# Transformer layer with routed experts, complex-decay recurrence, and attention

A Trainium2 kernel in raw Bass, and a series of changes to it. Each change is traced through the code, then its result is given.

The kernel handles 16 sequences of 256 tokens as 32 tiles of 128 tokens, in two halves of 16 tiles. The vector engine normalises the tokens and picks four of 32 experts for each one. The tensor engine counts ranks in PSUM banks 6 and 7, and gpsimd scatters token rows into the DRAM buffers `slot_rows`, which the sync queue fills with zeros beforehand and later loads in groups of four tiles for the expert matmuls. A recurrence driven by `phz`, a shared expert, an attention stage and a second set of eight experts follow. Each engine has its own program; named semaphores order the engines and the DMAs, and `Chain.link` makes an engine wait for its own last instruction.

## The inputs

The reference program's inputs, by name, type and shape:

~~~text
L0_attn_x: float32 [16, 256, 128]
L0_attn_phazor: float32 [128, 2]
L0_attn_phazor_init: float32 [128, 2]
L0_attn_last_conv_re: float32 [128]
L0_attn_last_conv_im: float32 [128]
L0_ffn_router_w: float32 [128, 32]
L0_ffn_w_gate: float32 [32, 128, 96]
L0_ffn_w_up: float32 [32, 128, 96]
L0_ffn_w_down: float32 [32, 96, 128]
L0_ffn_sh_gate: float32 [128, 256]
L0_ffn_sh_up: float32 [128, 256]
L0_ffn_sh_down: float32 [256, 128]
L0_ffn_sh_gate_w: float32 [128, 1]
L1_attn_wq: float32 [128, 128]
L1_attn_bq: float32 [128]
L1_attn_wk: float32 [128, 128]
L1_attn_bk: float32 [128]
L1_attn_wv: float32 [128, 128]
L1_attn_bv: float32 [128]
L1_ffn_w_gate: float32 [8, 128]
L1_ffn_w_fc: float32 [8, 64, 128]
L1_ffn_w_proj: float32 [8, 128, 64]
~~~

## The kernel

This version passes the check below. Parts that the changes do not touch are left out, as marked.

~~~python
from contextlib import ExitStack
import concourse.bass as bass
from concourse import mybir
ALU = mybir.AluOpType
ACT = mybir.ActivationFunctionType
AX = mybir.AxisListType
F32 = mybir.dt.float32
BF16 = mybir.dt.bfloat16
I32 = mybir.dt.int32
U32 = mybir.dt.uint32
P = 128
SEQ = 256
NSEQ = 16
NT = NSEQ * SEQ // P
GT = 4
NG = NT // GT
GW = GT * P
E0, I0, TOP0 = 32, 96, 4
ISH = 256
E1, I1 = 8, 64
CH1 = E1 * I1 // P
NH = 2
HT = NT // NH
ST = -(-(HT * P * TOP0 + E0 * (P - 1)) // P // GT) * GT
SG = ST // GT
FSEQ = NSEQ // 2
VW = P + 1
NORM_AT = {-1: 3, 4: 4, 6: 5, 8: 6, 10: 7}
BATCHES = ((0, 2), (2, 2), (4, 1), (5, 1), (6, 1), (7, 1))
BT = 8
EARLY = 2
EPS = 1e-5
FIRST = 2
SCALE = float(P) ** -0.5
class Chain:
    def __init__(self, eng, sem):
        self.eng, self.sem, self.n, self.base = eng, sem, 0, 0
    def mark(self, ins):
        self.n += 1
        ins.then_inc(self.sem, 1)
        return self.base + self.n
    def after(self, mark):
        self.eng.wait_ge(self.sem, mark)
    def link(self, ins):
        self.after(self.mark(ins))
    def link_beside(self, step, count):
        done = [0]
        def link(ins):
            m = self.mark(ins)
            if done[0] < count:
                step(done[0])
                done[0] += 1
            self.after(m)
        return link
def turned(b):
    return NORM_AT.get(b)
def summed(b):
    for ahead in (2, 1):
        if b >= 0 and turned(b + ahead) is not None:
            return 2 * turned(b + ahead) + 2 - ahead
    return None
def gated(b):
    if b == -1:
        return 0
    for k, (first, count) in enumerate(BATCHES[1:], 1):
        if turned(b - 2) == first + count - 1:
            return k
    return None
def batch_of(b):
    for k, (first, count) in enumerate(BATCHES):
        if first <= b // 2 < first + count:
            return k, b - 2 * first
def rsqrt_steps(nc, link, y, v, h):
    w = y.shape[-1]
    yi, vi, half, t = y.bitcast(I32), v.bitcast(I32), h[:, 0:w], h[:, w:2 * w]
    link(nc.vector.tensor_scalar(yi, vi, 1, None, ALU.logical_shift_right))
    nc.vector.tensor_scalar(half, v, -0.5, None, ALU.mult)
    link(nc.vector.tensor_scalar(yi, yi, -1.0, float(0x5F3759DF), ALU.mult, ALU.add))
    for _ in range(3):
        link(nc.vector.tensor_tensor(t, y, y, ALU.mult))
        link(nc.vector.tensor_tensor(t, t, half, ALU.mult))
        link(nc.vector.scalar_tensor_tensor(out=y, in0=t, scalar=1.5, in1=y, op0=ALU.add, op1=ALU.mult))
def build(nc, x, phazor, phazor_init, last_re, last_im, router_w, w_gate, w_up, w_down, sh_gate, sh_up,
          sh_down, sh_gate_w, wq, bq, wk, bk, wv, bv, w_gate1, w_fc, w_proj, out):
    slot_rows = [nc.dram_tensor(f"slot_rows{r}", [ST * P, P], F32, kind="Internal").ap() for r in range(NH)]
    expert_rows = [nc.dram_tensor(f"expert_rows{r}", [ST * P, P], F32, kind="Internal").ap() for r in range(NH)]
    slot_groups = [t.rearrange("(g p j) d -> g p (j d)", p=P, j=GT) for t in slot_rows]
    expert_groups = [t.rearrange("(g p j) d -> g p (j d)", p=P, j=GT) for t in expert_rows]
    x_rows = x.rearrange("b (t p) d -> p (b t) d", p=P)
    out_rows = out.rearrange("b (t p) d -> b p t d", p=P)
    ctx = ExitStack()
    with ctx:
        def sb(name, shape, dt=F32):
            return ctx.enter_context(nc.sbuf_tensor(name, shape, dt))
        def sem(name):
            return ctx.enter_context(nc.semaphore(name))
# ... lines 97 to 103 left out
        top_w = sb("top_w", [P, NT * TOP0])
        slot_of = sb("slot_of", [P, NT * TOP0], I32)
        tile_expert = sb("tile_expert", [1, NH * ST], I32)
        ident = sb("ident", [P, P])
        ones = sb("ones", [P, P])
# ... lines 109 to 125 left out
        ident_bf = sb("ident_bf", [P, P], BF16)
        zeros = sb("zeros", [P, 2048])
        iota_e = sb("iota_e", [P, E0])
        iota_t1 = sb("iota_t1", [P, SEQ])
# ... lines 130 to 211 left out
        ps = ctx.enter_context(nc.psum_tensor("ps", [P, 8, 512], F32))
        def bank(n, width=512):
            return ps[:, n, 0:width]
        x_in = [sem(f"x_in{g}") for g in range(NG)]
        phz_in = sem("phz_in")
        rw_in = sem("rw_in")
        w_in = sem("w_in")
        we_in = sem("we_in")
        zero_set = sem("zero_set")
        filled = [sem(f"filled{r}") for r in range(NH)]
        pool_c = sem("pool_c")
        sel_in = sem("sel_in")
# ... lines 224 to 230 left out
        xT_sb = sem("xT_sb")
        lg_ps = sem("lg_ps")
        lg_sb = sem("lg_sb")
        tw_in = sem("tw_in")
        tw_exp = sem("tw_exp")
        picked_ready = sem("picked_ready")
        rank_ps = sem("rank_ps")
        ex_ready = sem("ex_ready")
        exT_row = sem("exT_row")
        routed = sem("routed")
        slots_ready = sem("slots_ready")
        sent = [sem(f"sent{r}") for r in range(NH)]
        mag_ready = sem("mag_ready")
        tables = sem("tables")
        decay_ready = sem("decay_ready")
        exp_ready = sem("exp_ready")
        sh_ps = sem("sh_ps")
        sh_silu = sem("sh_silu")
        sh_gated = sem("sh_gated")
        sh_hid = sem("sh_hid")
        sh_dn = sem("sh_dn")
        sh_done = sem("sh_done")
        recurred = sem("recurred")
        s_ps = sem("s_ps")
        s_tok = sem("s_tok")
# ... lines 256 to 290 left out
        parts_zero = sem("parts_zero")
        d_p = sem("d_p")
        d_pT = sem("d_pT")
        d_pTs = sem("d_pTs")
        d_o = sem("d_o")
        d_os = sem("d_os")
        d_rden = sem("d_rden")
        d_moe = sem("d_moe")
        d_mth = sem("d_mth")
        d_fin = sem("d_fin")
        stored = [sem(f"stored{u}") for u in range(2)]
        N_W = 12
        N_FILL = 6
        RANKS_AFTER, IDS_AFTER = 2, 6
        N = NH * SG
        def half_starts(n):
            return n % SG == 0
        def half_ends(n):
            return n % SG == SG - 1
        def turned_s(n):
            b = EARLY - 1 + n // 2
            return b if n and n % 2 == 0 and b < NSEQ else None
        def norm_step(n):
            since = n - (NH * SG + 1 - 5 * FSEQ // 2)
            return (since // 5, since % 5) if since >= 0 else (0, -1)
        block = ctx.enter_context(nc.Block())
        @block.sync
        def _(sp):
            for t, (a, b, src) in enumerate(((0, 2, phazor), (2, 4, phazor_init),
                                             (4, 5, last_re.rearrange("(d a) -> d a", a=1)),
                                             (5, 6, last_im.rearrange("(d a) -> d a", a=1)))):
                sp.dma_start(phz[:, a:b], src).then_inc(phz_in, 16)
            for g in range(NG):
                sp.dma_start(x_tok[:, g * GT:(g + 1) * GT, :],
                             x_rows[:, g * GT:(g + 1) * GT, :]).then_inc(x_in[g], 16)
            sp.dma_start(rw[:, 0:E0], router_w).then_inc(rw_in, 16)
            sp.dma_start(rw[:, E0:E0 + 1], sh_gate_w).then_inc(rw_in, 16)
            n = 0
            for dst, src in (
                (raw_g1[:], w_gate1),
                (shg[:], sh_gate),
                (shu[:], sh_up),
                (shd[:], sh_down.rearrange("(c p) h -> p c h", p=P)),
                (raw1[:, 0, :], wq),
# ... lines 335 to 338 left out
                (bv_r[:], bv.rearrange("(a d) -> a d", a=1)),
                (raw_fc[:], w_fc.rearrange("(c e) i h -> (e i) c h", c=CH1)),
                (raw_pr[:], w_proj.rearrange("e h i -> h e i")),
            ):
                sp.dma_start(dst, src).then_inc(w_in, 16)
                n += 1
            assert n == N_W
            sp.wait_ge(pool_c, 7)
            for k in (1, 2):
                sp.dma_start(expert_sel[k * E1:(k + 1) * E1, :, :], expert_sel[0:E1, :, :]).then_inc(sel_in, 16)
            sp.wait_ge(zero_set, 1)
            for r in range(NH):
                flat = slot_rows[r].rearrange("(p c a n) d -> p c a (n d)", p=P, c=N_FILL, n=GT)
                for c in range(N_FILL):
                    sp.dma_start(flat[:, c, :, :], zeros[:, 0:GW].rearrange("p (a n) -> p a n", a=1)
                                 .to_broadcast([P, ST // GT // N_FILL, GW])).then_inc(filled[r], 16)
                if r == 0:
                    sp.dma_start(w_gu[:, :, 0:I0], w_gate.rearrange("e h i -> h e i")).then_inc(we_in, 16)
                    sp.dma_start(w_gu[:, :, I0:2 * I0], w_up.rearrange("e h i -> h e i")).then_inc(we_in, 16)
                    sp.dma_start(w_dn[:].rearrange("i (e h) -> i e h", e=E0),
                                 w_down.rearrange("e i h -> i e h")).then_inc(we_in, 16)
            def store(r, it, slot):
                sp.wait_ge(e_out, r * SG + it + 1)
                sp.dma_start(expert_groups[r][bass.ds(it, 1), :, :].rearrange("a p n -> (a p) n"),
                             eo[slot]).then_inc(e_stored[slot], 16)
            def load(r, it, slot):
                if not (isinstance(it, int) and it < 4 and r == 0):
                    sp.wait_ge(e_xT, r * SG + it - 4 + 1)
                sp.dma_start(rows[slot], slot_groups[r][bass.ds(it, 1), :, :]
                             .rearrange("a p n -> (a p) n")).then_inc(rows_in[slot], 16)
            LAG = 7
            for r in range(NH):
                if r:
                    for it in range(SG - LAG, SG):
                        store(r - 1, it, it % 4)
                sp.wait_ge(sent[r], 16 * HT * TOP0)
                for it in range(8):
                    load(r, it, it % 4)
                    if it >= LAG:
                        store(r, it - LAG, (it - LAG) % 4)
                with sp.Fori(2, SG // 4) as i:
                    for s in range(4):
                        load(r, i * 4 + s, s)
                        store(r, i * 4 + s - LAG, (s - LAG) % 4)
            def store_out(b, u):
                sp.wait_ge(d_fin, b + 1)
                sp.dma_start(out_rows[bass.ds(b, 1), :, :, :].rearrange("a p t d -> (a p) t d"),
                             fin[u]).then_inc(stored[u], 16)
            for it in range(SG - LAG, SG):
                store(NH - 1, it, it % 4)
            with sp.Fori(0, NSEQ // 2 - 1) as i:
                for u in range(2):
                    store_out(i * 2 + u, u)
            for u in range(2):
                store_out(NSEQ - 2 + u, u)
            for s in range(2):
                sp.wait_ge(stored[s], 16 * NSEQ // 2)
        @block.gpsimd
        def _(pool):
            chain = Chain(pool, pool_link)
            g = nc.gpsimd
            chain.link(g.memset(ident[:], 0.0))
            g.affine_select(out=ident[:], in_=ident[:], compare_op=ALU.not_equal, fill=1.0, base=0,
                            pattern=[[-1, P]], channel_multiplier=1).then_inc(pool_c, 1)
            pool.wait_ge(pool_c, 1)
            chain.link(g.memset(not_before[:], 0.0))
            g.affine_select(out=not_before[:], in_=not_before[:], compare_op=ALU.is_gt, fill=-1.0, base=0,
                            pattern=[[1, P]], channel_multiplier=-1).then_inc(pool_c, 1)
            g.iota(iota_e[:], [[1, E0]], base=0, channel_multiplier=0,
# ... lines 408 to 412 left out
            g.tensor_copy(ident_bf[:], ident[:]).then_inc(pool_c, 1)
            chain.link(g.memset(expert_sel[:], 1.0))
            chain.link(g.affine_select(out=expert_sel[:], in_=expert_sel[:], compare_op=ALU.is_ge, fill=0.0,
                                       base=0, pattern=[[P, CH1], [1, P]], channel_multiplier=-I1))
            g.affine_select(out=expert_sel[:], in_=expert_sel[:], compare_op=ALU.is_ge, fill=0.0,
                            base=I1 - 1, pattern=[[-P, CH1], [-1, P]], channel_multiplier=I1).then_inc(pool_c, 1)
            def scaled(dst, table, by):
                return g.tensor_scalar(dst, table, by, None, ALU.mult)
            def cmul(re, im, ar, ai, br, bi, t0, t1):
                scaled(re, ar, br)
                scaled(im, ai, br)
                scaled(t0, ai, bi)
                chain.link(scaled(t1, ar, bi))
                g.tensor_tensor(re, re, t0, ALU.subtract)
                return g.tensor_tensor(im, im, t1, ALU.add)
            pool.wait_ge(phz_in, 64)
            pool.wait_ge(mag_ready, 1)
            g.memset(trig[:, 0, 0:1], 1.0)
            g.memset(trig[:, 1, 0:1], 0.0)
            g.tensor_copy(trig[:, 0, 1:2], cs[:, 1:2])
            chain.link(g.tensor_copy(trig[:, 1, 1:2], cs[:, 2:3]))
            n = 1
            while n < SEQ:
                last = cmul(trig[:, 0, n + 1:2 * n + 1], trig[:, 1, n + 1:2 * n + 1],
                            trig[:, 0, 1:n + 1], trig[:, 1, 1:n + 1], trig[:, 0, n:n + 1], trig[:, 1, n:n + 1],
                            tab_tmp[:, 0:n], tab_tmp[:, n:2 * n])
                n *= 2
                if n < SEQ:
                    chain.link(last)
            last.then_inc(tables, 1)
            g.memset(gate_parts[:], 0.0).then_inc(parts_zero, 1)
            for r in range(NH):
                pool.wait_ge(filled[r], 16 * N_FILL)
                for t in range(HT):
                    if t in (0, FIRST):
                        pool.wait_ge(slots_ready, r * 2 + 1 + t // FIRST)
                    for k in range(TOP0):
                        n = (r * HT + t) * TOP0 + k
                        g.indirect_dma_start(
                            out=slot_rows[r], out_offset=bass.IndirectOffsetOnAxis(ap=slot_of[:, n:n + 1], axis=0),
                            in_=xn_tok[:, r * HT + t, :], in_offset=None).then_inc(sent[r], 16)
            for b in range(NSEQ):
                r = b // (NSEQ // NH)
                if b % (NSEQ // NH) == 0:
                    for u in range(4):
                        pool.wait_ge(e_stored[u], 16 * (r + 1) * SG // 4)
                if b >= 4:
                    pool.wait_ge(c_f, b - 3)
                for j in range(2 * TOP0):
                    n = b * 2 * TOP0 + j
# ... lines 463 to 466 left out
        def _(pe):
            pe.wait_ge(pool_c, 1)
            pe.wait_ge(rw_in, 32)
            def logits_of(it):
                pe.wait_ge(xT_sb, it + 1)
                if it >= 2:
                    pe.wait_ge(lg_sb, it - 1)
                for j in range(GT):
                    mm = pe.matmul(ps[:, 2 + it % 2, j * (E0 + 1):(j + 1) * (E0 + 1)],
                                   xnT[:, (it * GT + j) * P:(it * GT + j + 1) * P], rw[:], start=True, stop=True)
                mm.then_inc(lg_ps, 1)
            def ranks(r):
                pe.wait_ge(pool_c, 7)
                w = GT * E0
                for g in range(HT // GT):
                    pe.wait_ge(picked_ready, r * HT // GT + g + 1)
                    of = picked[:, g * GT * TOP0:(g + 1) * GT * TOP0, :].rearrange("p (t k) e -> p t k e", k=TOP0)
                    for to, rows_before in ((6, not_before), (7, ones_bf)):
                        for k in range(TOP0):
                            if to == 6:
                                into, chosen = ps[:, 6, g * w:(g + 1) * w], of[:, :, k, :]
                            else:
                                into = bank(7).rearrange("p (e t) -> p e t", t=HT)[:, :, g * GT:(g + 1) * GT]
                                chosen = of[:, :, k, :].rearrange("p t e -> p e t")
                            mm = pe.matmul(into, rows_before[:], chosen, start=(k == 0), stop=(k == TOP0 - 1))
                mm.then_inc(rank_ps, 1)
            def tile_ids(r):
                pe.wait_ge(ex_ready, r + 1)
                pe.transpose(ps[0:1, 7, 0:ST], tile_ex[0:ST, :], ident[0:ST, 0:ST]).then_inc(exT_row, 1)
            def turn_half(r):
                for it in range(r * NG // NH, (r + 1) * NG // NH):
                    pe.wait_ge(xn_ready, it + 1)
                    if it >= 2:
                        pe.wait_ge(xT_sb, it - 1)
                    for j in range(GT):
                        mm = pe.transpose(ps[:, it % 2, j * P:(j + 1) * P], xn_tok[:, it * GT + j, :], ident[:])
                    mm.then_inc(xT_ps, 1)
                    if it % (NG // NH):
                        logits_of(it - 1)
                logits_of((r + 1) * NG // NH - 1)
# ... lines 507 to 523 left out
            pe.matmul(ps[0:3, 5, P:2 * P], ones[0:1, 0:3], bv_r[:], start=True, stop=True)
            pe.matmul(ps[0:3, 5, 2 * P:2 * P + 1], bqk[:, 0:1].to_broadcast([P, 3]), bqk[:, 1:2], start=True,
                      stop=True).then_inc(wT_ps, 1)
            tile_ids(0)
# ... lines 528 to 548 left out
            def turn_s(b):
                pe.wait_ge(recurred, b + 1)
                if not (isinstance(b, int) and b == 0):
                    pe.wait_ge(s_tok, b)
                for j in range(2):
                    mm = pe.transpose(ps[:, 7, j * P:(j + 1) * P], s_rec[:, j * P:(j + 1) * P], ident[:])
                mm.then_inc(s_ps, 1)
            HS = NSEQ // NH
# ... lines 557 to 579 left out
            def ids(at):
                _, v = nc.values_load_multi_w_load_instructions(
                    tile_expert[0:1, bass.ds(at, GT)], engines=[mybir.EngineType.PE], min_val=0, max_val=E0 - 1,
                    skip_runtime_bounds_check_because="VectorE clamps the ids to E0 - 1")
                return v
            def rows_T(n, slot, fills, first=False):
                pe.wait_ge(rows_in[slot], fills * 16)
                if not first:
                    pe.wait_ge(e_xTs, n)
                for j in range(GT):
                    mm = pe.transpose(ps[:, 0, j * P:(j + 1) * P], rows[slot][:, j * P:(j + 1) * P], ident[:])
                mm.then_inc(e_xT, 1)
            def act_T(n, u, first=False):
                pe.wait_ge(e_act, n + 1)
                if not first:
                    pe.wait_ge(e_aTs, n)
                for j in range(GT):
                    mm = pe.transpose(ps[0:I0, 5, j * P:(j + 1) * P], act[u][:, j, :], ident[:])
                mm.then_inc(e_aT, 1)
# ... lines 599 to 616 left out
            def turn_xn(p):
                pe.wait_ge(c_xn, p + 1)
                for j in range(4):
                    mm = pe.transpose(ps[:, 7, j * P:(j + 1) * P], xn1[:, j, :], ident[:])
                mm.then_inc(c_xnT, 1)
            def gate_logits(p):
                pe.wait_ge(c_xn_kept, p + 1)
                for j in range(4):
                    mm = pe.matmul(ps[:, 7, 2 * SEQ - (4 - j) * E1:2 * SEQ - (3 - j) * E1],
                                   xn_tok[:, p * 4 + j, :], g1T[:], start=True, stop=True)
                return mm
            def turn_between(p):
                if p:
                    pe.wait_ge(c_lgs, p)
                turn_xn(p)
            def logits_between(p):
                gate_logits(p).then_inc(c_lg, 1)
            def start_half(n):
                rows_T(n, n % 4, n // 4 + 1, n == 0)
                rows_T(n + 1, (n + 1) % 4, (n + 1) // 4 + 1)
                gate_up(n, n % 2, ids(n * GT), n == 0)
# ... lines 638 to 674 left out
            def turn_gates(k):
                pe.wait_ge(d_gate, k + 1)
                for j in range(4 * BATCHES[k][1]):
                    mm = pe.matmul(ps[:, j // 4, (j % 4) * P:(j % 4 + 1) * P],
                                   gate_parts[:, j, :, :].rearrange("p a e -> p (a e)"), ident_bf[:],
                                   start=True, stop=True)
                mm.then_inc(d_gT, 1)
            pe.wait_ge(sel_in, 32)
            pe.wait_ge(biases, 2)
            def turned_rows(b):
                return xn_tok[:, b * 2:b * 2 + 2, :]
            def project(b):
                pe.wait_ge(c_xn_kept, b // 2 + 1)
                if b:
                    pe.wait_ge(d_nmx, b)
                pe.matmul(ps[:, 6, 0:SEQ], w1T[:, 0:P], turned_rows(b), start=True, stop=True).then_inc(d_qk, 1)
# ... lines 691 to 698 left out
            def scores(b):
                pe.wait_ge(d_qks, b + 1)
                for j in range(2):
                    mm = pe.matmul(ps[:, 6, j * SEQ:(j + 1) * SEQ], key_of[:, j * P:(j + 1) * P], turned_rows(b),
                                   start=True, stop=True)
                mm.then_inc(d_s, 1)
            def hidden_of(b):
                if b:
                    pe.wait_ge(d_hg, b)
                for c in range(CH1):
                    mm = pe.matmul(ps[:, 4 + c // 2, (c % 2) * SEQ:(c % 2 + 1) * SEQ], fcT[:, c, :], turned_rows(b),
                                   start=True, stop=True)
                mm.then_inc(d_h, 1)
# ... lines 712 to 720 left out
            def spread_gates(b, batch, place):
                pe.wait_ge(d_gTs, batch + 1)
                for c in range(CH1):
                    mm = pe.matmul(ps[:, c // 2, (c % 2) * SEQ:(c % 2 + 1) * SEQ], expert_sel[:, c, :],
                                   gT[batch % 2][:, place * SEQ:(place + 1) * SEQ], start=True, stop=True)
                mm.then_inc(d_gb, 1)
# ... lines 727 to 753 left out
                spread_gates(b, batch, place)
                if b + 1 < NSEQ:
                    scores(b + 1)
                if turned(b - 1) is not None:
                    pe.wait_ge(d_vs, b + 2)
                    turn_xn(turned(b - 1))
                output(b, u)
            expert_sum(NSEQ - 1, 1, False)
        @block.scalar
        def _(sc):
            a = nc.scalar
            chain = Chain(sc, act_link)
            sc.wait_ge(mag_ready, 1)
            sc.wait_ge(pool_c, 7)
            a.activation(cs[:, 4:5], cs[:, 3:4], ACT.Exp).then_inc(exp_ready, 1)
            a.activation(decay_t1[:], iota_t1[:], ACT.Exp, scale=cs[:, 3:4]).then_inc(exp_ready, 1)
            sc.wait_ge(exp_ready, 1)
            steps = iota_t1[:].rearrange("p (a t) -> p a t", a=1).to_broadcast([P, 2, SEQ])
            chain.link(a.activation(decay[:], steps, ACT.Identity, bias=cs[:, 4:5], scale=0.0))
            a.activation(decay[:, :, 0:1], steps[:, :, 0:1], ACT.Copy, scale=0.0).then_inc(decay_ready, 1)
            def copy_logits(it):
                sc.wait_ge(lg_ps, it + 1)
                a.copy(logits[:, it * GT:(it + 1) * GT, :].rearrange("p t e -> p (t e)"),
                       bank(2 + it % 2, GT * (E0 + 1))).then_inc(lg_sb, 1)
            def exp_top(r):
                sc.wait_ge(tw_in, r + 1)
                a.activation(tw[:], tw[:], ACT.Exp).then_inc(tw_exp, 1)
            def copy_half(r):
                for it in range(r * NG // NH, (r + 1) * NG // NH):
                    sc.wait_ge(xT_ps, it + 1)
                    a.copy(xnT[:, it * GW:(it + 1) * GW], bank(it % 2)).then_inc(xT_sb, 1)
                    if it % (NG // NH):
                        copy_logits(it - 1)
# ... lines 787 to 792 left out
            sc.wait_ge(wT_ps, 4)
            a.copy(w1T[:], bank(2, 2 * P + 2)).then_inc(wT_sb, 1)
            a.copy(fcT[:].rearrange("p a b -> p (a b)"), bank(3)).then_inc(wT_sb, 1)
            a.copy(prT[:].rearrange("p a b -> p (a b)"), bank(4)).then_inc(wT_sb, 1)
            a.copy(g1T[:], bank(5, E1))
            a.copy(bv_all, ps[0:3, 5, P:P + VW]).then_inc(wT_sb, 1)
            def stage_s(it, u):
                sc.wait_ge(sh_ps, it + 1)
                if it >= 2:
                    sc.wait_ge(sh_hid, it - 1)
                a.activation(hs_t[u][:].rearrange("p a t -> p (a t)"), bank(2 * u), ACT.Silu).then_inc(sh_silu, 1)
            def copy_s(b):
                sc.wait_ge(s_ps, b + 1)
                a.copy(xnT[:, bass.ds(b * SEQ, SEQ)], ps[:, 7, 0:SEQ]).then_inc(s_tok, 1)
# ... lines 807 to 814 left out
            def copy_xT(n, u):
                sc.wait_ge(e_xT, n + 1)
                if not (isinstance(n, int) and n < 2):
                    sc.wait_ge(e_gu, n - 1)
                a.copy(exT[u], bank(0)).then_inc(e_xTs, 1)
            def silu_gate(n, u):
                sc.wait_ge(e_gu, n + 1)
# ... lines 822 to 826 left out
            def copy_out(n, slot, rnd):
                sc.wait_ge(e_dn, n + 1)
                if not (isinstance(rnd, int) and rnd == 0):
                    sc.wait_ge(e_stored[slot], rnd * 16)
                a.copy(eo[slot], bank(6)).then_inc(e_out, 1)
            for r in range(NH):
                sc.wait_ge(filled[r], 16 * N_FILL)
            def copy_aT(n, u):
                sc.wait_ge(e_aT, n + 1)
                if not (isinstance(n, int) and n < 2):
                    sc.wait_ge(e_dn, n - 1)
                a.copy(actT[u][:], ps[0:I0, 5, :]).then_inc(e_aTs, 1)
            def silu_f(p):
                sc.wait_ge(c_f, 2 * p + 2)
                a.activation(f_act, f_sb, ACT.Silu).then_inc(c_fact, 1)
            def copy_xn(p):
                sc.wait_ge(c_xnT, p + 1)
                a.copy(xn_tok[:, bass.ds(p * 4, 4), :].rearrange("p a d -> p (a d)"), bank(7)).then_inc(c_xn_kept, 1)
            def copy_gate_logits(p):
                a.copy(lg1[:, bass.ds(p * 4, 4), :].rearrange("p a e -> p (a e)"),
                       ps[:, 7, 2 * SEQ - 4 * E1:2 * SEQ]).then_inc(c_lgs, 1)
            def logits_between(p, count):
                sc.wait_ge(c_lg, count)
                copy_gate_logits(p)
            def start_half(n):
                copy_xT(n, n % 2)
                copy_xT(n + 1, (n + 1) % 2)
                silu_gate(n, n % 2)
# ... lines 855 to 868 left out
            def tanh_gates(k):
                sc.wait_ge(d_gd, k + 1)
                a.activation(gth[:], gd[:], ACT.Tanh, scale=0.5).then_inc(d_gth, 1)
# ... lines 872 to 890 left out
            def tanh_f(p):
                sc.wait_ge(c_f, 2 * p + 2)
                a.activation(f_act, f_sb, ACT.Tanh, scale=0.5).then_inc(c_fact, 1)
            def tanh_moe(b, first):
                sc.wait_ge(d_moe, b + 1)
                if not first:
                    sc.wait_ge(d_fin, b)
                a.activation(mth[:], bank(3, SEQ), ACT.Tanh, scale=0.5).then_inc(d_mth, 1)
            def weigh_output(b, u):
                sc.wait_ge(d_rden, b + 1)
# ... lines 901 to 908 left out
            def shift_projected(b):
                sc.wait_ge(d_qk, b + 1)
                if b:
                    sc.wait_ge(d_s, b)
                a.activation(key_of, ps[:, 6, 0:SEQ], ACT.Identity, bias=w1T[:, 2 * P + 1:2 * P + 2],
                             scale=-SCALE).then_inc(d_qks, 1)
            def keep_values(b, u):
                sc.wait_ge(d_v, b + 1)
                if b >= 2:
                    sc.wait_ge(d_o, b - 1)
                a.copy(v_sb[u], ps[:, 7, 0:2 * VW].rearrange("p (a d) -> p a d", a=2)).then_inc(d_vs, 1)
            shift_projected(0)
            keep_values(0, 0)
            for b in range(NSEQ):
# ... lines 923 to 941 left out
                sc.wait_ge(d_pT, b + 1)
                a.copy(pT[:].rearrange("p a b -> p (a b)"), bank(2)).then_inc(d_pTs, 1)
                if turned(b - 2) is not None:
                    sc.wait_ge(d_v, b + 2)
# ... lines 946 to 959 left out
        def _(dve):
            v = nc.vector
            chain = Chain(dve, dve_link)
            link = chain.link
            v.memset(zeros[:, 0:GW], 0.0).then_inc(zero_set, 1)
            v.memset(ones_bf[:], 1.0)
            v.memset(ones[:], 1.0)
            link(v.memset(not_first, 1.0))
            link(v.memset(not_first[:, :, 0:1], 0.0))
            def row_stats(t):
                if t % GT == 0:
                    dve.wait_ge(x_in[t // GT], 16)
                return v.bn_stats(stats[:, t, :], x_tok[:, t, :])
            def norm0(r, beside=None):
                beside = beside or (lambda k: None)
                T0, T1 = r * HT, (r + 1) * HT
                for t in range(T0, T1):
                    last = row_stats(t)
                    if t % 4 == 3:
                        beside((t - T0) // 4)
                link(last)
                m, va, t = mean[:, T0:T1], var[:, T0:T1], rtmp[:, 0:HT]
                s = stats[:, T0:T1, :]
                link(v.tensor_tensor(t, s[:, :, 1], s[:, :, 4], ALU.subtract))
                v.tensor_tensor(va, s[:, :, 2], s[:, :, 5], ALU.add)
                v.tensor_tensor(m, s[:, :, 1], s[:, :, 4], ALU.add)
                link(v.tensor_tensor(t, t, t, ALU.mult))
                v.tensor_scalar(m, m, 0.5, None, ALU.mult)
                link(v.tensor_scalar(t, t, 0.25, EPS, ALU.mult, ALU.add))
                link(v.scalar_tensor_tensor(out=va, in0=va, scalar=1.0 / P, in1=t, op0=ALU.mult, op1=ALU.add))
                rsqrt_steps(nc, link, rstd[:, T0:T1], va, rtmp[:])
                for t in range(T0, T1):
                    last = v.tensor_scalar(xn_tok[:, t, :], x_tok[:, t, :], mean[:, t:t + 1], rstd[:, t:t + 1],
                                           ALU.subtract, ALU.mult)
                    if t % GT == GT - 1:
                        last.then_inc(xn_ready, 1)
                        beside(4 + (t - T0) // 4)
            def route(r, beside=None):
# ... lines 998 to 1000 left out
                pk4 = picked[:].rearrange("p (t k) e -> p t k e", k=TOP0)
                experts = iota_e[:].rearrange("p (a b e) -> p a b e", a=1, b=1).to_broadcast([P, GT, TOP0, E0])
                for g in range(HT // GT):
                    tiles = slice(g * GT, (g + 1) * GT)
                    dve.wait_ge(lg_sb, r * HT // GT + g + 1)
                    for t in range(g * GT, (g + 1) * GT):
                        last = v.max(top8[:, t, :], logits[:, T0 + t, 0:E0])
                    link(last)
                    for t in range(g * GT, (g + 1) * GT):
                        last = v.max_index(top8_i[:, t, :], top8[:, t, :], logits[:, T0 + t, 0:E0])
                    link(last)
                    if g == HT // GT - 1:
                        v.tensor_tensor(tw[:], top8[:, :, 0:TOP0], top8[:, :, 0:1].to_broadcast([P, HT, TOP0]),
                                        ALU.subtract).then_inc(tw_in, 1)
                    v.tensor_tensor(pk4[:, tiles, :, :], experts, top8_i[:, tiles, 0:TOP0]
                                    .rearrange("p t (k a) -> p t k a", a=1).to_broadcast([P, GT, TOP0, E0]),
                                    ALU.is_equal).then_inc(picked_ready, 1)
                    beside(g)
                dve.wait_ge(rank_ps, r + 1)
                link(v.tensor_tensor_scan(cum_em.rearrange("p e t -> p (e t)"), not_first.rearrange("p e t -> p (e t)"),
                                          bank(7), 0.0, ALU.mult, ALU.add))
                beside(4)
                link(v.tensor_scalar(cnt_i[:], cum_em[:, :, HT - 1], float(P - 1), None, ALU.add))
                link(v.tensor_scalar(cnt_i[:], cnt_i[:], 7, None, ALU.logical_shift_right))
                link(v.tensor_copy(tiles_e[:], cnt_i[:]))
                link(v.tensor_tensor_scan(tile_end[:], ones[:, 0:E0], tiles_e[:], 0.0, ALU.mult, ALU.add))
                link(v.tensor_tensor(tiles_e[:], tile_end[:], tiles_e[:], ALU.subtract))
                link(v.tensor_scalar(tiles_e[:], tiles_e[:], float(P), None, ALU.mult))
                for c, (a, b) in enumerate(((0, FIRST), (FIRST, HT))):
                    link(v.tensor_tensor(cum_em[:, :, a:b], cum_em[:, :, a:b], tiles_e[:]
                                         .rearrange("p (e a) -> p e a", a=1).to_broadcast([P, E0, b - a]), ALU.add))
                    link(v.tensor_tensor(pos[:, a:b, :], ps[:, 6, a * E0:b * E0].rearrange("p (t e) -> p t e", e=E0),
                                         cum_em[:, :, a:b].rearrange("p e t -> p t e"), ALU.add))
                    for k in range(TOP0):
                        last = v.tensor_tensor(oh4[:, a:b, k, :], pk4[:, a:b, k, :], pos[:, a:b, :], ALU.mult)
                    link(last)
                    beside(5 + 2 * c)
                    of = slice(a * TOP0, b * TOP0)
                    link(v.tensor_reduce(top_f[:, of], onehot[:, of, :], AX.X, ALU.add))
                    sl = slot_of[:, (T0 + a) * TOP0:(T0 + b) * TOP0]
                    link(v.tensor_copy(slot_i[:, of], top_f[:, of]))
                    v.tensor_scalar(sl, slot_i[:, of], 9, 9, ALU.logical_shift_right, ALU.logical_shift_left)
                    link(v.tensor_scalar(slot_a[:, of], slot_i[:, of], P - 1, 2, ALU.bitwise_and, ALU.logical_shift_left))
                    link(v.tensor_tensor(sl, sl, slot_a[:, of], ALU.add))
                    link(v.tensor_scalar(slot_a[:, of], slot_i[:, of], 7, GT - 1, ALU.logical_shift_right, ALU.bitwise_and))
                    v.tensor_tensor(sl, sl, slot_a[:, of], ALU.add).then_inc(slots_ready, 1)
                    if c == 0:
                        link(v.tensor_scalar(tile_cmp[0:ST, :], tile_end[0:ST, :], iota_p[0:ST, 0:1], None, ALU.is_le))
                        link(v.tensor_reduce(tile_ex[0:ST, :], tile_cmp[0:ST, :], AX.X, ALU.add))
                        v.tensor_scalar(tile_ex[0:ST, :], tile_ex[0:ST, :], float(E0 - 1), None, ALU.min).then_inc(ex_ready, 1)
                        beside(6)
                        dve.wait_ge(tw_exp, r + 1)
                        link(v.tensor_reduce(tsum[:], tw[:], AX.X, ALU.add))
                        link(v.reciprocal(tsum[:], tsum[:]))
                        v.tensor_tensor(top_w[:, T0 * TOP0:(T0 + HT) * TOP0].rearrange("p (t k) -> p t k", k=TOP0), tw[:],
                                        tsum[:].rearrange("p (t a) -> p t a", a=1).to_broadcast([P, HT, TOP0]), ALU.mult)
                dve.wait_ge(exT_row, r + 1)
                v.tensor_copy(tile_expert[:, r * ST:(r + 1) * ST], ps[0:1, 7, 0:ST]).then_inc(routed, 1)
            dve.wait_ge(phz_in, 64)
            link(v.tensor_tensor(cs[:, 9:10], phz[:, 1:2], phz[:, 1:2], ALU.mult))
            link(v.scalar_tensor_tensor(out=cs[:, 0:1], in0=phz[:, 0:1], scalar=phz[:, 0:1], in1=cs[:, 9:10],
                                        op0=ALU.mult, op1=ALU.add))
            rsqrt_steps(nc, link, cs[:, 13:14], cs[:, 0:1], cs[:, 14:16])
            v.tensor_scalar(cs[:, 1:3], phz[:, 0:2], cs[:, 13:14], None, ALU.mult)
            link(v.tensor_tensor(cs[:, 3:4], cs[:, 0:1], cs[:, 13:14], ALU.mult))
            v.tensor_scalar(cs[:, 3:4], cs[:, 3:4], -1.0, None, ALU.mult).then_inc(mag_ready, 1)
            norm0(0)
            dve.wait_ge(pool_c, 7)
            route(0)
            def shared_hidden(it):
                u = it % 2
                dve.wait_ge(sh_silu, it + 1)
                if it >= 2:
                    dve.wait_ge(sh_dn, it - 1)
                v.tensor_tensor(hs_h[u][:].rearrange("p a t -> p (a t)"), hs_t[u][:].rearrange("p a t -> p (a t)"),
                                bank(2 * u + 1), ALU.mult).then_inc(sh_hid, 1)
            def shared_gated(it):
                dve.wait_ge(sh_dn, it + 1)
                v.tensor_tensor(sh_tok[:, it * 2:it * 2 + 2, :],
                                ps[:, 4 + it % 2, 0:SEQ].rearrange("p (a d) -> p a d", a=2),
                                sh_gate_t[:, it * 2:it * 2 + 2].rearrange("p (n a) -> p n a", a=1)
                                .to_broadcast([P, 2, P]), ALU.mult).then_inc(sh_done, 1)
            def shared_step(it):
                shared_hidden(it)
                if it % HS:
                    shared_gated(it - 1)
            def twice(row):
                return row.rearrange("p (a t) -> p a t", a=1).to_broadcast([P, 2, SEQ])
            def recurrence(it, turn):
                xg = xnT[:, bass.ds(it * SEQ, SEQ)]
                flat = rec[:].rearrange("p a t -> p (a t)")
                if turn == 0:
                    if not (isinstance(it, int) and it == 0):
                        dve.wait_ge(recurred, it)
                    link(v.tensor_tensor(rec[:], twice(xg), trig[:, :, 0:SEQ], ALU.mult))
                    link(v.tensor_tensor_scan(flat, decay[:].rearrange("p a t -> p (a t)"), flat, 0.0,
                                              ALU.mult, ALU.add))
                    link(v.tensor_tensor(rec[:], rec[:], out_cs[:], ALU.mult))
                else:
                    link(v.tensor_tensor(rec[:, 0, :], rec[:, 0, :], rec[:, 1, :], ALU.add))
                    if not (isinstance(it, int) and it == 0):
# ... lines 1102 to 1122 left out
            HS = NSEQ // NH
# ... lines 1124 to 1167 left out
            def sum_experts(b):
                marks = []
                for n in range(2 * TOP0):
                    sum_step(b, n, marks)
            def row(b, j):
                return x_tok[:, b * 2 + j, :]
# ... lines 1174 to 1190 left out
            def rstd1(beside=None):
                marks = []
                lk = link if beside is None else chain.link_beside(lambda n: sum_step(beside, n, marks), 2 * TOP0)
                lk(v.tensor_scalar(v1[:], mv1[:, :, 1], EPS, None, ALU.add))
                rsqrt_steps(nc, lk, r1[:], v1[:], t1[:])
# ... lines 1196 to 1202 left out
            def each(w, nt):
                return w.rearrange("p (t a) -> p t a", a=1).to_broadcast([P, nt, E1])
# ... lines 1205 to 1281 left out
            def gate_hidden(b, u):
                dve.wait_ge(d_gb, b + 1)
                dve.wait_ge(d_hg, b + 1)
                v.tensor_tensor(hg[u], hg[u], ps[:, 0:2, :].rearrange("p a (b n) -> p (a b) n", b=2),
                                ALU.mult).then_inc(d_hs, 1)
# ... lines 1287 to 1313 left out
_INS = ['L0_attn_x', 'L0_attn_phazor', 'L0_attn_phazor_init', 'L0_attn_last_conv_re', 'L0_attn_last_conv_im',
# ... lines 1315 to 1317 left out
_OUTS = [((NSEQ, SEQ, P), 'float32')]
def kernel(**inputs):
# ... lines 1320 to 1325 left out
    for name in _INS:
        a = _np.ascontiguousarray(inputs[name])
        arrays[f"in_{name}_dram"] = a
        args.append(nc.dram_tensor(f"in_{name}_dram", a.shape, _mybir.dt.from_np(a.dtype), kind="ExternalInput").ap())
    for i, (shape, dtype) in enumerate(_OUTS):
        dt = _mybir.dt.from_np(_np.dtype(dtype))
        args.append(nc.dram_tensor(f"out_{i}_dram", shape, dt, kind="ExternalOutput").ap())
# ... lines 1333 to 1337 left out
~~~

## The check

Each version is built for the chip and then run in the instruction-level simulator with its race detector on. The run must end, and the outputs must be finite and agree with the reference within bounds. A version can fail by a data race (a PSUM bank conflict among them), a semaphore race, a deadlock, NaN or inf, wrong values, a read of memory that it has not written, or a refusal by the build. The simulator fills memory that was never written with NaN and refuses most reads of bytes that still belong to an earlier tile.

## Change 1, to the kernel above

~~~diff
--- before.py
+++ after.py
@@ -300,7 +300,7 @@
         d_fin = sem("d_fin")
         stored = [sem(f"stored{u}") for u in range(2)]
         N_W = 12
-        N_FILL = 6
+        N_FILL = 0
         RANKS_AFTER, IDS_AFTER = 2, 6
         N = NH * SG
         def half_starts(n):
@@ -348,10 +348,6 @@
                 sp.dma_start(expert_sel[k * E1:(k + 1) * E1, :, :], expert_sel[0:E1, :, :]).then_inc(sel_in, 16)
             sp.wait_ge(zero_set, 1)
             for r in range(NH):
-                flat = slot_rows[r].rearrange("(p c a n) d -> p c a (n d)", p=P, c=N_FILL, n=GT)
-                for c in range(N_FILL):
-                    sp.dma_start(flat[:, c, :, :], zeros[:, 0:GW].rearrange("p (a n) -> p a n", a=1)
-                                 .to_broadcast([P, ST // GT // N_FILL, GW])).then_inc(filled[r], 16)
                 if r == 0:
                     sp.dma_start(w_gu[:, :, 0:I0], w_gate.rearrange("e h i -> h e i")).then_inc(we_in, 16)
                     sp.dma_start(w_gu[:, :, I0:2 * I0], w_up.rearrange("e h i -> h e i")).then_inc(we_in, 16)
~~~

The change sets N_FILL to 0 and removes the DMAs that write zeros into slot_rows before the scatter. Two things are to be checked: whether every row of slot_rows[r] that load brings into rows has been written by then, and whether the waits for 16 * N_FILL on filled[r] still give pool and sc all the order they need.

With `HT` = 16, `P` = 128, `TOP0` = 4 and `E0` = 32, `ST` is 96, so each `slot_rows[r]` has 96 * 128 = 12288 rows. The scatter issues 16 * 4 = 64 indirect DMAs of 128 rows, which is 8192 rows. `route` rounds every expert's count up to whole tiles by adding `float(P - 1)` and shifting right by 7, so the unwritten rows lie inside the experts' last tiles as well as after them. `load` brings in all `SG` = 24 groups: eight in the plain loop and 16 in `sp.Fori(2, SG // 4)`.

With the zero fill gone, at least 4096 of the loaded rows have no writer. `sp.wait_ge(sent[r], 16 * HT * TOP0)` proves only that the scatter landed. The simulator holds NaN in those rows, and `load` carries it towards `rows`.

The waits on `filled[r]` now ask for 16 * 0 = 0 and pass at once. No fill remains that a scatter could overtake or that the scalar engine would have to wait for, so they leave no ordering gap. The failure is the NaN in the never-written padding rows.

Verdict: it produces NaN or inf.

Result: the version produced NaN or inf.

~~~text
NonfiniteError: slot_rows0 has 1920 nan elements, 2.9296875%
~~~

## Change 2, to the kernel above

~~~diff
--- before.py
+++ after.py
@@ -79,6 +79,14 @@
     for _ in range(3):
         link(nc.vector.tensor_tensor(t, y, y, ALU.mult))
         link(nc.vector.tensor_tensor(t, t, half, ALU.mult))
+        link(nc.vector.scalar_tensor_tensor(out=y, in0=t, scalar=1.5, in1=y, op0=ALU.add, op1=ALU.mult))
+def rsqrt_column(nc, link, y, v, h):
+    yi, vi, half, t = y.bitcast(I32), v.bitcast(I32), h[:, 0:1], h[:, 1:2]
+    link(nc.vector.tensor_scalar(yi, vi, 1, None, ALU.logical_shift_right))
+    nc.vector.tensor_scalar(half, v, -0.5, None, ALU.mult)
+    link(nc.vector.tensor_scalar(yi, yi, -1.0, float(0x5F3759DF), ALU.mult, ALU.add))
+    for _ in range(3):
+        link(nc.vector.scalar_tensor_tensor(out=t, in0=y, scalar=half, in1=y, op0=ALU.mult, op1=ALU.mult))
         link(nc.vector.scalar_tensor_tensor(out=y, in0=t, scalar=1.5, in1=y, op0=ALU.add, op1=ALU.mult))
 def build(nc, x, phazor, phazor_init, last_re, last_im, router_w, w_gate, w_up, w_down, sh_gate, sh_up,
           sh_down, sh_gate_w, wq, bq, wk, bk, wv, bv, w_gate1, w_fc, w_proj, out):
@@ -316,10 +324,6 @@
         block = ctx.enter_context(nc.Block())
         @block.sync
         def _(sp):
-            for t, (a, b, src) in enumerate(((0, 2, phazor), (2, 4, phazor_init),
-                                             (4, 5, last_re.rearrange("(d a) -> d a", a=1)),
-                                             (5, 6, last_im.rearrange("(d a) -> d a", a=1)))):
-                sp.dma_start(phz[:, a:b], src).then_inc(phz_in, 16)
             for g in range(NG):
                 sp.dma_start(x_tok[:, g * GT:(g + 1) * GT, :],
                              x_rows[:, g * GT:(g + 1) * GT, :]).then_inc(x_in[g], 16)
@@ -481,15 +485,12 @@
                 for g in range(HT // GT):
                     pe.wait_ge(picked_ready, r * HT // GT + g + 1)
                     of = picked[:, g * GT * TOP0:(g + 1) * GT * TOP0, :].rearrange("p (t k) e -> p t k e", k=TOP0)
-                    for to, rows_before in ((6, not_before), (7, ones_bf)):
+                    totals = bank(7).rearrange("p (e t) -> p t e", t=HT)[:, g * GT:(g + 1) * GT, :]
+                    for into, rows_before in ((totals, ones_bf), (ps[:, 6, g * w:(g + 1) * w], not_before)):
                         for k in range(TOP0):
-                            if to == 6:
-                                into, chosen = ps[:, 6, g * w:(g + 1) * w], of[:, :, k, :]
-                            else:
-                                into = bank(7).rearrange("p (e t) -> p e t", t=HT)[:, :, g * GT:(g + 1) * GT]
-                                chosen = of[:, :, k, :].rearrange("p t e -> p e t")
-                            mm = pe.matmul(into, rows_before[:], chosen, start=(k == 0), stop=(k == TOP0 - 1))
-                mm.then_inc(rank_ps, 1)
+                            mm = pe.matmul(into, rows_before[:], of[:, :, k, :], start=(k == 0), stop=(k == TOP0 - 1))
+                        if g == HT // GT - 1:
+                            mm.then_inc(rank_ps, 1)
             def tile_ids(r):
                 pe.wait_ge(ex_ready, r + 1)
                 pe.transpose(ps[0:1, 7, 0:ST], tile_ex[0:ST, :], ident[0:ST, 0:ST]).then_inc(exT_row, 1)
@@ -763,6 +764,10 @@
         def _(sc):
             a = nc.scalar
             chain = Chain(sc, act_link)
+            for t, (lo, hi, src) in enumerate(((0, 2, phazor), (2, 4, phazor_init),
+                                             (4, 5, last_re.rearrange("(d a) -> d a", a=1)),
+                                             (5, 6, last_im.rearrange("(d a) -> d a", a=1)))):
+                sc.dma_start(phz[:, lo:hi], src).then_inc(phz_in, 16)
             sc.wait_ge(mag_ready, 1)
             sc.wait_ge(pool_c, 7)
             a.activation(cs[:, 4:5], cs[:, 3:4], ACT.Exp).then_inc(exp_ready, 1)
@@ -1016,7 +1021,7 @@
                                     .rearrange("p t (k a) -> p t k a", a=1).to_broadcast([P, GT, TOP0, E0]),
                                     ALU.is_equal).then_inc(picked_ready, 1)
                     beside(g)
-                dve.wait_ge(rank_ps, r + 1)
+                dve.wait_ge(rank_ps, 2 * r + 1)
                 link(v.tensor_tensor_scan(cum_em.rearrange("p e t -> p (e t)"), not_first.rearrange("p e t -> p (e t)"),
                                           bank(7), 0.0, ALU.mult, ALU.add))
                 beside(4)
@@ -1026,6 +1031,7 @@
                 link(v.tensor_tensor_scan(tile_end[:], ones[:, 0:E0], tiles_e[:], 0.0, ALU.mult, ALU.add))
                 link(v.tensor_tensor(tiles_e[:], tile_end[:], tiles_e[:], ALU.subtract))
                 link(v.tensor_scalar(tiles_e[:], tiles_e[:], float(P), None, ALU.mult))
+                dve.wait_ge(rank_ps, 2 * r + 2)
                 for c, (a, b) in enumerate(((0, FIRST), (FIRST, HT))):
                     link(v.tensor_tensor(cum_em[:, :, a:b], cum_em[:, :, a:b], tiles_e[:]
                                          .rearrange("p (e a) -> p e a", a=1).to_broadcast([P, E0, b - a]), ALU.add))
@@ -1060,7 +1066,7 @@
             link(v.tensor_tensor(cs[:, 9:10], phz[:, 1:2], phz[:, 1:2], ALU.mult))
             link(v.scalar_tensor_tensor(out=cs[:, 0:1], in0=phz[:, 0:1], scalar=phz[:, 0:1], in1=cs[:, 9:10],
                                         op0=ALU.mult, op1=ALU.add))
-            rsqrt_steps(nc, link, cs[:, 13:14], cs[:, 0:1], cs[:, 14:16])
+            rsqrt_column(nc, link, cs[:, 13:14], cs[:, 0:1], cs[:, 14:16])
             v.tensor_scalar(cs[:, 1:3], phz[:, 0:2], cs[:, 13:14], None, ALU.mult)
             link(v.tensor_tensor(cs[:, 3:4], cs[:, 0:1], cs[:, 13:14], ALU.mult))
             v.tensor_scalar(cs[:, 3:4], cs[:, 3:4], -1.0, None, ALU.mult).then_inc(mag_ready, 1)
~~~

The change loads phz from the scalar queue, gives the one-column reciprocal root its own rsqrt_column, and issues the bank 7 totals before the bank 6 ranks, each with its own rank_ps increment. Two things are to be checked: whether rsqrt_column's pointer scalar half is complete before its first reader, and whether rank_ps at 2 * r + 1 and 2 * r + 2 covers all bank 7 and bank 6 matmuls of half r.

`half` is written by `nc.vector.tensor_scalar(half, v, -0.5, None, ALU.mult)` without a link. The next instruction, on `yi`, is linked, so the engine waits for it before the first `scalar_tensor_tensor` reads `scalar=half`. The Trainium skill's page "PSUM — Partial Sum Buffer" calls the vector queue strict FIFO, so that wait also stands behind `half`, one instruction earlier. Each later write of `t` and `y` is linked before its reader.

`ranks` runs g from 0 to 3, and in each g issues four matmuls into `totals`, then four into bank 6. Only g = 3 increments: once after the last bank 7 matmul and once after the last bank 6 matmul. The same page says matmuls complete in program order, so half r gives 2 * r + 1 for all of bank 7 and 2 * r + 2 for all of bank 6. The scan of `bank(7)` follows the first wait, and reads of `ps[:, 6, ...]` follow the second.

The scalar queue alone now loads `phz`: four transfers make 64, all issued before `sc.wait_ge(mag_ready, 1)`, so no circle forms.

Verdict: it passes the check.

Result: the version passed the check.

## Change 3, on top of change 2

~~~diff
--- before.py
+++ after.py
@@ -79,14 +79,6 @@
     for _ in range(3):
         link(nc.vector.tensor_tensor(t, y, y, ALU.mult))
         link(nc.vector.tensor_tensor(t, t, half, ALU.mult))
-        link(nc.vector.scalar_tensor_tensor(out=y, in0=t, scalar=1.5, in1=y, op0=ALU.add, op1=ALU.mult))
-def rsqrt_column(nc, link, y, v, h):
-    yi, vi, half, t = y.bitcast(I32), v.bitcast(I32), h[:, 0:1], h[:, 1:2]
-    link(nc.vector.tensor_scalar(yi, vi, 1, None, ALU.logical_shift_right))
-    nc.vector.tensor_scalar(half, v, -0.5, None, ALU.mult)
-    link(nc.vector.tensor_scalar(yi, yi, -1.0, float(0x5F3759DF), ALU.mult, ALU.add))
-    for _ in range(3):
-        link(nc.vector.scalar_tensor_tensor(out=t, in0=y, scalar=half, in1=y, op0=ALU.mult, op1=ALU.mult))
         link(nc.vector.scalar_tensor_tensor(out=y, in0=t, scalar=1.5, in1=y, op0=ALU.add, op1=ALU.mult))
 def build(nc, x, phazor, phazor_init, last_re, last_im, router_w, w_gate, w_up, w_down, sh_gate, sh_up,
           sh_down, sh_gate_w, wq, bq, wk, bk, wv, bv, w_gate1, w_fc, w_proj, out):
@@ -248,6 +240,7 @@
         routed = sem("routed")
         slots_ready = sem("slots_ready")
         sent = [sem(f"sent{r}") for r in range(NH)]
+        mag_guess = sem("mag_guess")
         mag_ready = sem("mag_ready")
         tables = sem("tables")
         decay_ready = sem("decay_ready")
@@ -430,7 +423,14 @@
                 g.tensor_tensor(re, re, t0, ALU.subtract)
                 return g.tensor_tensor(im, im, t1, ALU.add)
             pool.wait_ge(phz_in, 64)
-            pool.wait_ge(mag_ready, 1)
+            pool.wait_ge(mag_guess, 1)
+            inv, step = cs[:, 13:14], cs[:, 15:16]
+            for _ in range(3):
+                chain.link(g.tensor_scalar(step, inv, cs[:, 14:15], None, ALU.mult))
+                chain.link(g.tensor_scalar(step, step, inv, 1.5, ALU.mult, ALU.add))
+                chain.link(g.tensor_scalar(inv, inv, step, None, ALU.mult))
+            chain.link(g.tensor_scalar(cs[:, 1:3], phz[:, 0:2], inv, None, ALU.mult))
+            g.tensor_scalar(cs[:, 3:4], cs[:, 0:1], inv, -1.0, ALU.mult, ALU.mult).then_inc(mag_ready, 1)
             g.memset(trig[:, 0, 0:1], 1.0)
             g.memset(trig[:, 1, 0:1], 0.0)
             g.tensor_copy(trig[:, 0, 1:2], cs[:, 1:2])
@@ -1066,10 +1066,10 @@
             link(v.tensor_tensor(cs[:, 9:10], phz[:, 1:2], phz[:, 1:2], ALU.mult))
             link(v.scalar_tensor_tensor(out=cs[:, 0:1], in0=phz[:, 0:1], scalar=phz[:, 0:1], in1=cs[:, 9:10],
                                         op0=ALU.mult, op1=ALU.add))
-            rsqrt_column(nc, link, cs[:, 13:14], cs[:, 0:1], cs[:, 14:16])
-            v.tensor_scalar(cs[:, 1:3], phz[:, 0:2], cs[:, 13:14], None, ALU.mult)
-            link(v.tensor_tensor(cs[:, 3:4], cs[:, 0:1], cs[:, 13:14], ALU.mult))
-            v.tensor_scalar(cs[:, 3:4], cs[:, 3:4], -1.0, None, ALU.mult).then_inc(mag_ready, 1)
+            link(v.tensor_scalar(cs[:, 13:14].bitcast(I32), cs[:, 0:1].bitcast(I32), 1, None, ALU.logical_shift_right))
+            v.tensor_scalar(cs[:, 14:15], cs[:, 0:1], -0.5, None, ALU.mult)
+            v.tensor_scalar(cs[:, 13:14].bitcast(I32), cs[:, 13:14].bitcast(I32), -1.0, float(0x5F3759DF),
+                            ALU.mult, ALU.add).then_inc(mag_guess, 1)
             norm0(0)
             dve.wait_ge(pool_c, 7)
             route(0)
~~~

The change leaves the first guess of the reciprocal root on the vector engine, signalled by mag_guess, and moves the Newton steps and the writes of cs[:, 1:4] to gpsimd. Two things are to be checked: whether mag_guess at 1 covers every column of cs that the gpsimd steps read, and whether every reader of cs[:, 1:4] on another engine is ordered behind those writes.

The gpsimd steps read columns 0, 13 and 14 of `cs`. Column 0 is linked on the vector engine. Column 13 gets its shift, linked, then column 14 gets `-0.5` times column 0, and the last write of column 13 carries `.then_inc(mag_guess, 1)`. The vector queue is strict FIFO, so column 14, written one instruction earlier, is behind that increment too. Column 15 is gpsimd's own scratch, written before it is read, and `pool.wait_ge(phz_in, 64)` covers `phz[:, 0:2]`.

All nine Newton instructions are linked on `pool_link`, and so is the write of `cs[:, 1:3]`. The write of `cs[:, 3:4]` is issued after that wait and carries `.then_inc(mag_ready, 1)`, so a count of 1 covers columns 1 to 3. The scalar engine, the one other engine that reads these columns in the printed lines, reads `cs[:, 3:4]` behind `sc.wait_ge(mag_ready, 1)`. The copies into `trig` read columns 1 and 2 on gpsimd itself, behind the link.

No circle arises: the scalar queue issues the `phz` loads before it waits for `mag_ready`, and the vector engine raises `mag_guess` after waiting for those loads and its own linked instructions alone.

Verdict: it passes the check.

Result: the version passed the check.

## Change 4, on top of change 2

~~~diff
--- before.py
+++ after.py
@@ -1021,7 +1021,7 @@
                                     .rearrange("p t (k a) -> p t k a", a=1).to_broadcast([P, GT, TOP0, E0]),
                                     ALU.is_equal).then_inc(picked_ready, 1)
                     beside(g)
-                dve.wait_ge(rank_ps, 2 * r + 1)
+                dve.wait_ge(rank_ps, r + 1)
                 link(v.tensor_tensor_scan(cum_em.rearrange("p e t -> p (e t)"), not_first.rearrange("p e t -> p (e t)"),
                                           bank(7), 0.0, ALU.mult, ALU.add))
                 beside(4)
~~~

The change lowers the wait in route before the scan of bank(7) from 2 * r + 1 to r + 1 on rank_ps. Two things are to be checked: whether rank_ps at r + 1 shows, for each r, that the bank 7 totals of that half are finished, and whether any other wait in route holds the scan behind those matmuls.

In the version it starts from, `ranks` raises `rank_ps` twice per half: half 0 gives 1 for the bank 7 totals and 2 for the bank 6 ranks, half 1 gives 3 and 4. The lowered wait asks for 1 at r = 0, which is right. At r = 1 it asks for 2, which half 0's bank 6 matmuls already supplied; `dve.wait_ge(rank_ps, 2 * r + 2)` in route(0) has even waited for that count already. The totals of half 1 end at 3, so the wait shows nothing about them.

The last totals matmuls of half 1 stand behind `pe.wait_ge(picked_ready, r * HT // GT + g + 1)` with the value 8. The vector engine raises that eighth count itself, by the `ALU.is_equal` instruction of g = 3, shortly before the scan. No wait ahead of that can cover those matmuls. The waits on `tw_exp`, `exT_row` and on `rank_ps` at 4 all come after the scan. `beside(g)`, called in between, waits on `rank_ps` in no printed line.

So the scan reads `bank(7)` while the tensor engine may still be writing its last four tiles' totals there, in the same bank and quadrants. That is an unordered PSUM access, and the hardware does not arbitrate it.

Verdict: it fails with a data race.

Result: the version failed with a data race.

~~~text
PsumBankConflict: PSUM bank conflict (core 0): DVE READ(ps) and the earlier PE WRITE(ps) both use PSUM bank 7, partitions 0-31, and nothing orders them: the earlier instruction is PE instruction #236 and engine DVE is only synchronized with PE instructions through #208. Two engines may not access one 2048-byte PSUM bank within the same 32-partition quadrant at the same time, reads included and whether or not their bytes overlap (here partitions 0-127 on PE and 0-127 on DVE): the bank is one single-ported RAM per partition and the hardware does not arbitrate. On trn2 the NEFF runs to completion and NRT reports TRAINIUM_NC_ERROR_TYPE_PSUM_COLLISION (NRT_EXEC_COMPLETED_WITH_ERR, code 1004), a colliding read can return corrupted data and a colliding Activation or DVE write is mostly dropped; measured for every pairing of a PE write, an Activation read or write and a DVE read or write in one block, clean across quadrants and across banks. Order the two with a semaphore wait, or put them on different banks. (neuron-cc's scheduler fences such pairs, in a pass concourse does not run; Tile serializes the accesses to each PSUM bank.)
[cut]
~~~
